# A change to a kernel

A Trainium2 kernel in raw Bass. Each change is traced through the code before it is run; then its result is given, and at the end why.

## The inputs

The reference program's inputs, by name, type and shape:

~~~text
L0_attn_x: float32 [8, 256, 128]
L0_attn_W_q: float32 [128, 128]
L0_attn_W_k: float32 [128, 128]
L0_attn_W_v: float32 [128, 128]
L0_attn_W_o: float32 [128, 128]
L0_ffn_gate_w: float32 [8, 128]
L0_ffn_shared_gate: float32 [256, 128]
L0_ffn_shared_up: float32 [256, 128]
L0_ffn_shared_down: float32 [128, 256]
L0_ffn_r_gate: float32 [8, 256, 128]
L0_ffn_r_up: float32 [8, 256, 128]
L0_ffn_r_down: float32 [8, 128, 256]
~~~

## The kernel

This version passes the check below. Parts that the changes do not touch are left out, as marked.

~~~python
from contextlib import ExitStack
import concourse.bass as bass
from concourse import mybir
from concourse.alu_op_type import AluOpType as ALU
import numpy as np
ACT = mybir.ActivationFunctionType
AX = mybir.AxisListType
F32 = mybir.dt.float32
BF16 = mybir.dt.bfloat16
I32 = mybir.dt.int32
U32 = mybir.dt.uint32
P = 128
D = 128
B, L = 8, 256
H, DH = 16, 8
F = 256
E = 8
N = B * L
TILES = N // P
CHUNK = 4
CHUNKS = TILES // CHUNK
# ... lines 22 to 25 left out
KROWS = 64
MCOL = 6 * DH
QUADS = H // 4
def build(nc, x_in, wqkv_in, wo_in, wgate_in, shgu_in, shdn_in, rgu_in, rdn_in, tab_in, tabb_in, out):
    ctx = ExitStack()
    with ctx:
        def sb(name, shape, dt):
            return ctx.enter_context(nc.sbuf_tensor(name, shape, dt))
# ... lines 34 to 39 left out
        wo = sb("wo", [D, D], F32)
# ... lines 41 to 47 left out
        ident = tab[:, 0:P]
# ... lines 49 to 52 left out
        before = tab[:, o + 16:o + 80].rearrange("p (e f) -> p e f", e=E)
        eminus8 = tab[:, o + 80:o + 88]
        tile_no = tab[:, o + 88:o + 88 + SLOT_TILES]
        identb = tabb[:, 0:P]
# ... lines 57 to 99 left out
        stats2 = sb("stats2", [P, 2, 6], F32)
        meanvar2 = sb("meanvar2", [P, 2, 2, 2], F32)
        rstd2 = sb("rstd2", [P, 2, 2], F32)
        xn2 = sb("xn2", [P, 2, 2, D], F32)
        xnT2 = sb("xnT2", [D, 2, L], F32)
        rc = sb("rc", [P, 2, 2 * D], F32)
# ... lines 106 to 125 stand in the diff
        ln_stats, ln_rstd, xn_ready = sem("ln_stats"), sem("ln_rstd"), sem("xn_ready")
        xT_filled, xT_copied = sem("xT_filled"), sem("xT_copied")
        lgT_filled, lgT_copied, lg_filled, lg_copied = (sem(n) for n in ("lgT_filled", "lgT_copied", "lg_filled", "lg_copied"))
        top_ready, tanh_ready, score_ready, onehot_ready = (sem(n) for n in ("top_ready", "tanh_ready", "score_ready", "onehot_ready"))
# ... lines 130 to 133 left out
        xgs_ready = sem("xgs_ready")
        gT_filled, gT_copied, gu_filled, rsilu, rh_ready = (sem(n) for n in ("gT_filled", "gT_copied", "gu_filled", "rsilu", "rh_ready"))
        hT_filled, hT_copied, ry_filled, ys_ready, ys_stored = (sem(n) for n in ("hT_filled", "hT_copied", "ry_filled", "ys_ready", "ys_stored"))
        gathered = sems("gathered", TILES)
# ... lines 138 to 145 stand in the diff
        roped, rotated, part1, rem_ready, part2, part3, vx_ready = (sem(n) for n in ("roped", "rotated", "part1", "rem_ready", "part2", "part3", "vx_ready"))
        s_filled, s_reduced, m_split = sem("s_filled"), sem("s_reduced"), sem("m_split")
        st_filled, exp_done, pv_done, pv_copied = sem("st_filled"), sem("exp_done"), sem("pv_done"), sem("pv_copied")
        o_ready = sem("o_ready")
        def wait_apart(eng, s, value):
            eng.wait_ge(s, value)
            if not isinstance(value, int):
                eng.sem_inc(waited, 1)
        class Steps:
            def __init__(self, eng, s):
                self.eng, self.s, self.n, self.moved = eng, s, 0, 0
            def link(self, ins):
                ins.then_inc(self.s, 1)
                self.n += 1
                wait_apart(self.eng, self.s, self.n + self.moved)
            def loop(self, i, start, step, body, per, turns):
                first = self.n
                self.moved = (i - start) * (per // step)
                body()
                assert self.n == first + per, self.n - first
                self.n, self.moved = first + per * turns, 0
        PAR = 2
        FIRST_LOOPED, END_LOOPED = 2, B - 3 - (B - 3 - 2) % PAR
        class Turn:
            def __init__(self, i, u, looped):
                self.i, self.u, self.v, self.looped = i, u, 1 - u, looped
                has = lambda k: looped or 0 <= i + k < B
# ... lines 173 to 179 stand in the diff
            with eng.Fori(FIRST_LOOPED // PAR, END_LOOPED // PAR) as w:
                i = w * PAR
                def body():
                    for k in range(PAR):
# ... lines 184 to 191 left out
        def routed(eng, turn, first):
            def run(j):
                turn(j, j % 2, lambda k: 0 <= j + k < SLOT_TILES and j + k >= 0)
            for j in range(first, RLOOP[0]):
# ... lines 196 to 203 left out
        def _(sp):
# ... lines 205 to 218 left out
            sp.dma_start(wo[:], wo_in).then_inc(aw_loaded, 16)
# ... lines 220 to 227 left out
            ov = out.rearrange("(c i p) d -> c p i d", p=P, i=CHUNK)
            for c in range(CHUNKS):
                sp.wait_ge(ffn_added, TILES + (c + 1) * CHUNK)
                sp.dma_start(ov[c], x[:, c * CHUNK:(c + 1) * CHUNK, :]).then_inc(out_stored, 16)
            sp.wait_ge(out_stored, 16 * CHUNKS)
        @block.gpsimd
        def _(pool):
            g = nc.gpsimd
            st = Steps(pool, pool_step)
            g.memset(neghalf[:], -0.5).then_inc(consts_set, 1)
            pool.wait_ge(consts_set, 1)
            def ffn_rstd(n):
                for c in range(CHUNKS):
                    pool.wait_ge(ln_stats, n * CHUNKS + c + 1)
                    s = slice(c * CHUNK, (c + 1) * CHUNK)
                    st.link(g.tensor_scalar_add(rstd[:, s], meanvar[:, s, 1], EPS))
# ... lines 244 to 273 left out
                    g.indirect_dma_start(
                        yg[:, i, :], None, ys_dram, bass.IndirectOffsetOnAxis(ap=slot[:, i:i + 1], axis=0),
                        bounds_check=SLOT_TILES * P - 1, oob_is_err=False).then_inc(gathered[i], 16)
            ffn_rstd(0)
# ... lines 278 to 321 stand in the diff
                    vd = vx[v][:, t].rearrange("p (f s g) c -> p f s g c", f=2, s=2)
                    for k in range(2):
# ... lines 324 to 353 stand in the diff
            stage(1)
            gather(1)
        @block.scalar
        def _(act):
            a = nc.scalar
            def ffn(n):
                for c in range(CHUNKS):
                    act.wait_ge(xT_filled, n * CHUNKS + c + 1)
                    a.copy(xnT[:, c * 512:(c + 1) * 512], bank[c % 2][:]).then_inc(xT_copied, 1)
                def silu(c):
# ... lines 364 to 366 left out
                    for k in range(2):
                        ins = a.activation(sgate[:, k, :], bank[2 + k][:], ACT.Silu)
# ... lines 369 to 371 left out
                a.activation(tanh_half[:], top[:], ACT.Tanh, scale=0.5).then_inc(tanh_ready, 1)
                act.wait_ge(score_ready, n + 1)
                for i in range(TILES):
                    a.activation(xs[:, i, :], xn[:, i, :], ACT.Copy, scale=score[:, i:i + 1]).then_inc(xs_ready, 1)
# ... lines 376 to 378 left out
                def copy_gT(j, u):
                    act.wait_ge(gT_filled, j + (r + 1))
                    a.copy(xgT[:, u, :], bank[u][:, 0:P]).then_inc(gT_copied, 1)
                def turn(j, u, has):
                    if has(1):
# ... lines 384 to 386 left out
                        a.activation(rsg[:, 1 - u, :], bank[3 - u][:, 0:F], ACT.Silu).then_inc(rsilu, 1)
                    if has(3):
                        copy_gT(j + 3, 1 - u)
                    if has(0):
# ... lines 391 to 393 left out
                        a.copy(rhT[:, u, :, :].rearrange("p k s -> p (k s)"), bank[4 + u][:, 0:2 * P]).then_inc(hT_copied, 1)
                copy_gT(0, 0)
                copy_gT(1, 1)
                routed(act, turn, -1)
            def turn(T):
# ... lines 399 to 444 stand in the diff
        @block.vector
        def _(dve):
            v_ = nc.vector
            st = Steps(dve, dve_step)
            def normalise(o_, x_, mv, r_):
                return v_.tensor_scalar(o_, x_, mv, r_, ALU.subtract, ALU.mult)
            def ffn(n):
                def ln(c):
                    dve.wait_ge(ln_rstd, n * CHUNKS + c + 1)
                    for i in range(c * CHUNK, (c + 1) * CHUNK):
                        ins = normalise(xn[:, i, :], x[:, i, :], meanvar[:, i, 0:1], rstd[:, i:i + 1])
                        ins.then_inc(xn_ready, 1)
                for c in range(CHUNKS):
                    if n == 0:
                        dve.wait_ge(x_loaded[c], 16)
                    else:
                        dve.wait_ge(emptied["wo"], 2 * c + 2)
                    for i in range(c * CHUNK, (c + 1) * CHUNK):
                        ins = v_.bn_stats(stats[:, i, :], x[:, i, :])
                    st.link(ins)
                    for i in range(c * CHUNK, (c + 1) * CHUNK):
                        ins = v_.bn_aggr(meanvar[:, i, :], stats[:, i, :])
# ... lines 467 to 471 left out
                v_.tensor_copy(lgT[:], bank[7][:]).then_inc(lgT_copied, 1)
                dve.wait_ge(lg_filled, n + 1)
                src = bank[0][:].rearrange("p (c g k) -> p g c k", c=4, g=4)[:, :, :, 0:E]
                st.link(v_.tensor_copy(lg[:].rearrange("p (g c) e -> p g c e", g=4), src))
                lg_all = lambda a_: a_[:].unsqueeze(2).to_broadcast([P, TILES, E])
                v_.tensor_reduce(top[:], lg[:], AX.X, ALU.max).then_inc(top_ready, 1)
                dve.wait_ge(top_ready, n + 1)
                st.link(v_.tensor_tensor(is_top[:], lg[:], lg_all(top), ALU.is_equal))
                em8 = eminus8.unsqueeze(1).to_broadcast([P, TILES, E])
                st.link(v_.tensor_tensor(is_top[:], is_top[:], em8, ALU.mult))
                st.link(v_.tensor_reduce(first_top[:], is_top[:], AX.X, ALU.min))
                st.link(v_.tensor_tensor(onehot[:], em8, lg_all(first_top), ALU.is_equal))
                v_.tensor_copy(onehotb[:], onehot[:]).then_inc(onehot_ready, 1)
                dve.wait_ge(tanh_ready, n + 1)
                v_.tensor_scalar(score[:], tanh_half[:], 0.5, 0.5, ALU.mult, ALU.add).then_inc(score_ready, 1)
                def shared_hidden(c):
                    k0 = n * CHUNKS + c
                    dve.wait_ge(ssilu, 2 * k0 + 2)
                    dve.wait_ge(su_filled, k0 + 1)
                    if k0 >= 2:
                        dve.wait_ge(sy_filled, k0 - 1)
                    st.link(v_.tensor_tensor(sh[:, c % 2, 0, :], sgate[:, 0, :], bank[4][:], ALU.mult))
                    v_.tensor_tensor(sh[:, c % 2, 1, :], sgate[:, 1, :], bank[5][:], ALU.mult).then_inc(sh_ready, 1)
                def shared_add(c):
# ... lines 496 to 498 left out
                    v_.scalar_tensor_tensor(out=xc, in0=bank[6][:], scalar=0.5, in1=xc, op0=ALU.mult, op1=ALU.add).then_inc(sy_added, 1)
                dve.wait_ge(rank_filled, n + 1)
                rank = bank[7][:, 0:(TILES + 1) * E].rearrange("p (i e) -> p i e", e=E)
                st.link(v_.tensor_copy(total[:], rank[:, TILES, :]))
                st.link(v_.tensor_tensor(over[:], total[:].unsqueeze(2).to_broadcast([P, E, 16]),
                                         steps128.unsqueeze(1).to_broadcast([P, E, 16]), ALU.is_gt))
                st.link(v_.tensor_reduce(etiles[:], over[:], AX.X, ALU.add))
                st.link(v_.tensor_tensor(etb[:], before, etiles[:].unsqueeze(1).to_broadcast([P, E, E]), ALU.mult))
                st.link(v_.tensor_reduce(estart[:], etb[:], AX.X, ALU.add))
                st.link(v_.tensor_scalar(estart128[:], estart[:], float(P), None, ALU.mult))
                st.link(v_.tensor_tensor(slot8[:], rank[:, 0:TILES, :], estart128[:].unsqueeze(1).to_broadcast([P, TILES, E]), ALU.add))
                st.link(v_.tensor_tensor(slot8[:], slot8[:], onehot[:], ALU.mult))
                st.link(v_.tensor_reduce(slotf[:], slot8[:], AX.X, ALU.add))
                v_.tensor_copy(slot[:], slotf[:]).then_inc(slot_ready, 1)
                st.link(v_.tensor_tensor(eend[:], estart[:], etiles[:], ALU.add))
                st.link(v_.tensor_tensor(ended[:], eend[0:1, :].unsqueeze(1).to_broadcast([1, SLOT_TILES, E]),
                                         tile_no[0:1, :].unsqueeze(2).to_broadcast([1, SLOT_TILES, E]), ALU.is_le))
                st.link(v_.tensor_reduce(expertf[:], ended[:], AX.X, ALU.add))
                st.link(v_.tensor_scalar(expertf[:], expertf[:], float(E - 1), None, ALU.min))
# ... lines 518 to 524 left out
                def turn(j, u, has):
                    if has(1):
# ... lines 527 to 529 left out
                        v_.tensor_tensor(rh[:, 1 - u, :], rsg[:, 1 - u, :], bank[3 - u][:, F:2 * F], ALU.mult).then_inc(rh_ready, 1)
                    if has(-1):
                        dve.wait_ge(ry_filled, j + r)
                        v_.tensor_copy(ys[:, bass.ds(j - 1, 1), :].rearrange("p a d -> p (a d)"), bank[6 + (1 - u)][:, 0:D]).then_inc(ys_ready, 1)
# ... lines 534 to 536 left out
            def add_experts(n, i0, i1):
                if i0 == 0:
                    dve.wait_ge(sy_added, CHUNKS * (n + 1))
                for i in range(i0, i1):
                    dve.wait_ge(gathered[i], 16 * (n + 1))
# ... lines 542 to 555 stand in the diff
                    dve.wait_ge(filled[name], i + 3)
                    if T.from_(-1):
                        dve.wait_ge(rotated, 2 * (i + 1) + t + 1)
                    qk = sbank[t][:, 0:2 * D]
                    pairs, turned, sn = (a_.rearrange("p (r two) -> p r two", two=2) for a_ in (qk, rs[:, t, :], sin[:, t, :]))
                    v_.tensor_tensor(rc[:, t, :], qk, cos[:, t, :], ALU.mult)
                    v_.tensor_tensor(turned[:, :, 0], pairs[:, :, 1], sn[:, :, 0], ALU.mult)
                    v_.tensor_tensor(turned[:, :, 1], pairs[:, :, 0], sn[:, :, 1], ALU.mult).then_inc(roped, 1)
                    if T.from_(0):
                        dve.wait_ge(vx_ready, i + 1)
                    v_.tensor_copy(vstage[:, u, t, :], sbank[t][:, 2 * D:3 * D]).then_inc(emptied[name], 1)
                def tile(t, w=1):
# ... lines 568 to 612 stand in the diff
        @block.tensor
        def _(pe):
            t_ = nc.tensor
            def mm(o_, l, r, start=True, stop=True, **k):
                return t_.matmul(o_, l, r, start=start, stop=stop, **k)
            def ffn(n):
                if n == 0:
                    pe.wait_ge(tab_loaded, 32)
                else:
                    pe.wait_ge(emptied["wo"], B)
                    pe.wait_ge(exp_done, 16 * B)
                for c in range(CHUNKS):
# ... lines 625 to 627 left out
                    for i in range(CHUNK):
                        ins = t_.transpose(bank[c % 2][:, i * P:(i + 1) * P], xn[:, c * CHUNK + i, :], ident)
# ... lines 630 to 632 left out
                for c in range(CHUNKS):
                    pe.wait_ge(xT_copied, n * CHUNKS + c + 1)
                    ins = mm(bank[7][32 * c:32 * c + 32, :], wgate[:], xnT[:, c * 512:(c + 1) * 512])
                ins.then_inc(lgT_filled, 1)
                def shared_gate(c):
                    k0 = n * CHUNKS + c
                    if k0:
                        pe.wait_ge(ssilu, 2 * k0)
                    for k in range(2):
                        ins = mm(bank[2 + k][:], shgu[:, k * P:(k + 1) * P], xnT[:, c * 512:(c + 1) * 512])
                    ins.then_inc(sg_filled, 1)
                def shared_up(c):
                    k0 = n * CHUNKS + c
                    if k0:
                        pe.wait_ge(sh_ready, k0)
                    for k in range(2):
                        ins = mm(bank[4 + k][:], shgu[:, F + k * P:F + (k + 1) * P], xnT[:, c * 512:(c + 1) * 512])
                    ins.then_inc(su_filled, 1)
                def shared_down(c):
                    k0 = n * CHUNKS + c
                    pe.wait_ge(sh_ready, k0 + 1)
                    if k0:
                        pe.wait_ge(sy_added, k0)
                    for i in range(CHUNK):
                        for k in range(2):
                            ins = mm(bank[6][:, i * P:(i + 1) * P], sh[:, c % 2, k, i * P:(i + 1) * P], shdn[:, k, :],
# ... lines 659 to 662 left out
                for c in range(4):
                    ins = t_.transpose(bank[0][:, c * P:(c + 1) * P], lgT[:, c * P:(c + 1) * P], ident)
# ... lines 665 to 667 left out
                rank = bank[7][:, 0:(TILES + 1) * E]
                oh = onehotb[:]
                mm(rank[:, 0:TILES * E], upper, oh.rearrange("p i e -> p (i e)"), stop=False, skip_group_check=True)
                for i in range(TILES):
                    w = TILES - i
                    ins = mm(rank[:, (i + 1) * E:].rearrange("p (i e) -> p i e", e=E), onesb,
                             oh[:, i:i + 1, :].to_broadcast([P, w, E]), start=False, stop=(i == TILES - 1), skip_group_check=True)
# ... lines 675 to 684 left out
                def turn_g(j, u):
# ... lines 686 to 688 left out
                    t_.transpose(bank[u][:, 0:P], xgs[:, u, :], ident).then_inc(gT_filled, 1)
                def turn(j, u, has):
                    if has(1):
                        ex = t_.value_load(expert[0:1, bass.ds(j + 1, 1)], min_val=0, max_val=E - 1)
# ... lines 693 to 695 left out
                        mm(bank[3 - u][:], xgT[:, 1 - u, :], rgu[:, bass.ds(ex * (2 * F), 2 * F)]).then_inc(gu_filled, 1)
                    if has(3):
                        turn_g(j + 3, 1 - u)
                    if has(0):
                        pe.wait_ge(rh_ready, j + (r + 1))
                        for k in range(2):
                            ins = t_.transpose(bank[4 + u][:, k * P:(k + 1) * P], rh[:, u, k * P:(k + 1) * P], ident)
                        ins.then_inc(hT_filled, 1)
                    if has(-1):
                        v = 1 - u
                        ex = t_.value_load(expert[0:1, bass.ds(j - 1, 1)], min_val=0, max_val=E - 1)
# ... lines 707 to 709 left out
                        for k in range(2):
                            ins = mm(bank[6 + v][:, 0:D], rhT[:, v, k, :], rdn[:, bass.ds(ex * (2 * D) + k * D, D)], start=(k == 0), stop=(k == 1))
# ... lines 712 to 715 left out
            def turn(T):
                i, u, v = T.i, T.u, T.v
                def work_bank(name):
                    at = uses.index(name)
                    for back in range(2, 3 * len(uses), 2):
                        before_ = uses[(at - back) % len(uses)]
                        seq = i - (back - at + len(uses) - 1) // len(uses) + lag[before_]
                        if T.looped or 0 <= seq < B:
# ... lines 724 to 825 stand in the diff
                pe.wait_ge(s_, SLOT_TILES)
            attention(pe, turn)
            ffn(1)
TAB_COLS = P + 1024 + 88 + SLOT_TILES
TABB_COLS = 3 * P
def tables():
    f = np.float32
    freqs = np.exp((-np.log(10000.0)).astype(f) * np.arange(0, DH, 2, dtype=f) / f(DH)).astype(f)
    angle = (np.arange(L, dtype=f)[:, None] * freqs).astype(f)
    cos = np.tile(np.repeat(np.cos(angle), 2, axis=1), (1, 2 * H)).reshape(2, P, 2 * D).transpose(1, 0, 2).reshape(P, 4 * D)
    signed = np.stack([-np.sin(angle), np.sin(angle)], axis=-1).reshape(L, DH)
    sin = np.tile(signed, (1, 2 * H)).reshape(2, P, 2 * D).transpose(1, 0, 2).reshape(P, 4 * D)
# ... lines 838 to 842 left out
def kernel(L0_attn_x, L0_attn_W_q, L0_attn_W_k, L0_attn_W_v, L0_attn_W_o, L0_ffn_gate_w, L0_ffn_shared_gate,
# ... lines 844 to 852 left out
    arrays = {
        "x": np.reshape(L0_attn_x, (N, D)),
        "wqkv": cols(L0_attn_W_q, L0_attn_W_k, L0_attn_W_v),
        "wo": np.transpose(L0_attn_W_o),
# ... lines 857 to 870 left out
    return np.reshape(r.results[0]["out_x"], (B, L, D))
~~~

## The check

Each version is built for the chip and then run in the instruction-level simulator with its race detector on. The run must end, and the outputs must be finite and agree with the reference within bounds. A version can fail by a data race, a semaphore race, a deadlock, NaN or inf, wrong values, a read of memory that it has not written, or a refusal by the build. The simulator fills memory that was never written with NaN and refuses most reads of bytes that still belong to an earlier tile.

## Change 1, to the kernel above

~~~diff
--- before.py
+++ after.py
@@ -106,20 +106,20 @@
         rs = sb("rs", [P, 2, 2 * D], F32)
         rot = sb("rot", [P, 2, 2 * D], F32)
         rem = sb("rem", [P, 2, 2 * D], F32)
-        parts = [[sb(f"parts{u}{t}", [P, 2, H, KROWS], BF16) for t in range(2)] for u in range(2)]
+        parts = [sb(f"parts{u}", [P, 2, 2, H, KROWS], BF16) for u in range(2)]
         qT = [sb(f"qT{u}", [P, H // 2, L], BF16) for u in range(2)]
         kT = [sb(f"kT{u}", [P, H // 2, 2, L], BF16) for u in range(2)]
         vstage = sb("vstage", [P, 2, 2, D], F32)
         vx = [sb(f"vx{u}", [P, 2, H, 32], F32) for u in range(2)]
         negmax = sb("negmax", [P, 2, 2, H], F32)
-        mrem = sb("mrem", [P, 2, H], F32)
+        mrem = sb("mrem", [P, 2, H // 2], F32)
         probs = sb("probs", [P, 8, 2 * L], F32)
         pvs = sb("pvs", [P, 2, L], F32)
         rden = sb("rden", [P, 16, 2], F32)
         oatt = sb("oatt", [P, 2, D], F32)
         oT = sb("oT", [D, L], F32)
         bank = [ctx.enter_context(nc.psum_tensor(f"bank{i}", [P, 512], F32)) for i in range(8)]
-        work, sbank, stbank, pvbank = bank[0:2], bank[2:4], bank[4:6], bank[6:8]
+        work, sbank, stbank, pvbank = bank[0:2], bank[2:4], bank[4:7], bank[7]
         x_loaded = sems("x_loaded", CHUNKS)
         tab_loaded, shw_loaded, rw_loaded, aw_loaded = (sem(n) for n in ("tab_loaded", "shw_loaded", "rw_loaded", "aw_loaded"))
         consts_set, zeros_set, zeros_stored = sem("consts_set"), sem("zeros_set"), sem("zeros_stored")
@@ -138,8 +138,8 @@
         ffn_added, out_stored = sem("ffn_added"), sem("out_stored")
         waited = sem("waited")
         dve_step, pool_step = sem("dve_step"), sem("pool_step")
-        uses = ["q0", "k0", "q1", "k1", "back", "oT", "wo", "xT", "qm0", "qm1"]
-        lag = dict(q0=1, k0=1, q1=1, k1=1, back=-1, oT=-1, wo=-1, xT=3, qm0=1, qm1=1)
+        uses = ["back", "qa", "ka", "mb", "oT", "wo", "xT", "qb", "kb", "ma"]
+        lag = dict(back=-1, qa=1, ka=1, mb=0, oT=-1, wo=-1, xT=3, qb=1, kb=1, ma=1)
         filled = {n: sem("filled_" + n) for n in uses + ["qkv0", "qkv1"]}
         emptied = {n: sem("emptied_" + n) for n in uses + ["qkv0", "qkv1"]}
         a_stats, a_rstd, a_xn = sem("a_stats"), sem("a_rstd"), sem("a_xn")
@@ -173,7 +173,11 @@
                 self.e, self.m, self.pr, self.nx, self.f = (has(k) for k in (0, 1, 2, 3, -1))
             def from_(self, first):
                 return self.looped or self.i >= first
-        MADE = [0, 0, 0, 1, 3, 4, 6, 7, 9, 10, 12, 13, 15, 16, 16, 16]
+        HH = H // 2
+        def st_bank(u, h):
+            return (h + u) % 3
+        def st_before(u, h):
+            return next(d for d in range(1, H) if st_bank(u if d <= h else 1 - u, (h - d) % H) == st_bank(u, h))
         def attention(eng, turn, steps=None, per=0):
             for i in range(-3, FIRST_LOOPED):
                 turn(Turn(i, i % PAR, False))
@@ -278,44 +282,45 @@
             for u in range(2):
                 g.memset(kT[u][:].bitcast(F32), 0.0).then_inc(consts_set, 1)
                 g.memset(vx[u][:], 0.0).then_inc(consts_set, 1)
-                for t in range(2):
-                    g.memset(parts[u][t][:].bitcast(F32), 0.0).then_inc(consts_set, 1)
-            pool.wait_ge(consts_set, 9)
+                g.memset(parts[u][:].bitcast(F32), 0.0).then_inc(consts_set, 1)
+            pool.wait_ge(consts_set, 7)
             for u in range(2):
                 v5 = vx[u][:].rearrange("p t (f s g) c -> p (t f) s g c", f=2, s=2)
                 for s_ in range(2):
                     g.memset(v5[:, :, s_, :, 16 + s_:17 + s_], 1.0).then_inc(consts_set, 1)
-                for t in range(2):
-                    g.memset(parts[u][t][:, 1, :, MCOL:MCOL + 3], 1.0).then_inc(consts_set, 1)
+                g.memset(parts[u][:, :, 1, :, MCOL:MCOL + 3], 1.0).then_inc(consts_set, 1)
             scatter(0)
             stage(0)
             gather(0)
             def turn(T):
                 i, u, v = T.i, T.u, T.v
-                def split_max(t):
-                    wait_apart(pool, s_reduced, 16 * (i + 1) + 8 * t + 8)
-                    mc = [parts[v][t][:, 0, :, MCOL + k] for k in range(3)]
-                    st.link(g.tensor_copy(mc[0], negmax[:, v, t, :]))
-                    st.link(g.tensor_tensor(mrem[:, t, :], negmax[:, v, t, :], mc[0], ALU.subtract))
-                    st.link(g.tensor_copy(mc[1], mrem[:, t, :]))
-                    g.tensor_tensor(mc[2], mrem[:, t, :], mc[1], ALU.subtract).then_inc(m_split, 1)
+                def split_max(half):
+                    w, h0, unit = (u, HH, 2 * i + 1) if half == 0 else (v, 0, 2 * i + 2)
+                    wait_apart(pool, s_reduced, 8 * unit + 8)
+                    m = negmax[:, w, :, h0:h0 + HH]
+                    mc = [parts[w][:, :, 0, h0:h0 + HH, MCOL + k] for k in range(3)]
+                    st.link(g.tensor_copy(mc[0], m))
+                    st.link(g.tensor_tensor(mrem[:], m, mc[0], ALU.subtract))
+                    st.link(g.tensor_copy(mc[1], mrem[:]))
+                    g.tensor_tensor(mc[2], mrem[:], mc[1], ALU.subtract).then_inc(m_split, 1)
                 def rotate(t):
-                    if T.from_(0):
-                        wait_apart(pool, filled["qm1"], i + 1)
-                    g.memset(parts[u][t][:, 0, :, MCOL:MCOL + 3], 0.0)
+                    if t == 0:
+                        if T.from_(0):
+                            wait_apart(pool, filled["mb"], i + 1)
+                        g.memset(parts[u][:, :, 0, :, MCOL:MCOL + 3], 0.0)
                     wait_apart(pool, roped, 2 * (i + 2) + t + 1)
                     g.tensor_tensor(rot[:, t, :], rc[:, t, :], rs[:, t, :], ALU.add).then_inc(rotated, 1)
                 def remainder(t):
                     wait_apart(pool, part1, 2 * (i + 2) + t + 1)
                     r3 = lambda a: a[:, t, :].rearrange("p (q h d) -> p (q h) d", q=2, h=H)
-                    flat = parts[u][t][:].rearrange("p q h c -> p (q h) c")
+                    flat = parts[u][:, t].rearrange("p q h c -> p (q h) c")
                     g.tensor_tensor(r3(rem), r3(rot), flat[:, :, 2 * DH:3 * DH], ALU.subtract).then_inc(rem_ready, 1)
                 def third(t):
                     wait_apart(pool, part2, 2 * (i + 2) + t + 1)
                     for q, at in ((0, 3), (1, 0)):
                         ins = g.tensor_tensor(
-                            parts[u][t][:, q, :, at * DH:(at + 1) * DH], rem[:, t, q * D:(q + 1) * D].rearrange("p (h d) -> p h d", h=H),
-                            parts[u][t][:, q, :, 5 * DH:6 * DH], ALU.subtract)
+                            parts[u][:, t, q, :, at * DH:(at + 1) * DH], rem[:, t, q * D:(q + 1) * D].rearrange("p (h d) -> p h d", h=H),
+                            parts[u][:, t, q, :, 5 * DH:6 * DH], ALU.subtract)
                     ins.then_inc(part3, 1)
                 def values(t):
                     vs = vstage[:, v, t, :].rearrange("p (f s g d) -> p f s g d", f=2, s=2, g=4)
@@ -324,30 +329,28 @@
                         ins = g.tensor_copy(vd[:, :, k, :, k * DH:(k + 1) * DH], vs[:, :, k])
                     if t == 1:
                         ins.then_inc(vx_ready, 1)
-                if T.pr:
-                    rotate(0)
-                    rotate(1)
                 if T.m:
                     wait_apart(pool, emptied["qkv1"], i + 2)
                     if T.from_(1):
                         wait_apart(pool, pv_done, 4 * i)
                     values(0)
                     values(1)
+                if T.e:
+                    split_max(0)
                 if T.pr:
+                    rotate(0)
+                    rotate(1)
                     remainder(0)
                     remainder(1)
+                    third(0)
+                if T.m:
+                    split_max(1)
+                if T.pr:
+                    third(1)
                 if T.nx:
                     wait_apart(pool, a_stats, i + 4)
                     st.link(g.tensor_scalar_add(rstd2[:, v, :], meanvar2[:, v, :, 1], EPS))
                     g.tensor_tensor(rstd2[:, v, :], rstd2[:, v, :], neghalf[:, 0:2], ALU.pow).then_inc(a_rstd, 1)
-                if T.pr:
-                    third(0)
-                if T.m:
-                    split_max(0)
-                if T.pr:
-                    third(1)
-                if T.m:
-                    split_max(1)
             attention(pool, turn, st, 2 * (1 + 6))
             ffn_rstd(1)
             scatter(1)
@@ -399,46 +402,47 @@
                 i, u, v = T.i, T.u, T.v
                 def exponentials(h):
                     act.wait_ge(st_filled, 16 * i + h + 1)
-                    if T.from_(2) or (T.i == 1) or h >= 8:
+                    if T.from_(1) or h >= 8:
                         act.wait_ge(pv_done, 4 * i + (h // 4 - 1))
-                    a.activation(probs[:, h % 8, :], stbank[h % 2][:], ACT.Exp, scale=float(DH) ** -0.5).then_inc(exp_done, 1)
-                def copy_keys(t):
-                    name = f"k{t}"
+                    a.activation(probs[:, h % 8, :], stbank[st_bank(u, h)][:], ACT.Exp, scale=float(DH) ** -0.5).then_inc(exp_done, 1)
+                def copy_keys(half):
+                    name = ("ka", "kb")[half]
                     act.wait_ge(filled[name], i + 2)
-                    src = work[uses.index(name) % 2][:].bitcast(BF16).rearrange("p (r s) -> p r s", r=8)
+                    src = work[uses.index(name) % 2][:].bitcast(BF16).rearrange("p (r s) -> p r s", r=4)
                     for k in range(2):
-                        ins = a.copy(kT[v][64 * k:64 * k + 64, :, k, t * P:(t + 1) * P], src[64 * k:64 * k + 64])
+                        ins = a.copy(kT[v][64 * k:64 * k + 64, 4 * half:4 * half + 4, k, :], src[64 * k:64 * k + 64])
                     ins.then_inc(emptied[name], 1)
                 def part(t, rows, src, into, ready, done):
                     act.wait_ge(ready, 2 * (i + 2) + t + 1)
                     if ready is rotated and T.from_(0):
-                        act.wait_ge(filled["qm1"], i + 1)
+                        act.wait_ge(filled["mb"], i + 1)
                     for q in range(2):
                         part_of = src[:, t, q * D:(q + 1) * D].rearrange("p (h d) -> p h d", h=H)
-                        dst = parts[u][t][:, q, :, 0:MCOL].rearrange("p h (s d) -> p h s d", s=6)[:, :, into[q], :]
+                        dst = parts[u][:, t, q, :, 0:MCOL].rearrange("p h (s d) -> p h s d", s=6)[:, :, into[q], :]
                         ins = a.copy(dst, part_of.unsqueeze(2).to_broadcast([P, H, rows, DH]))
                     ins.then_inc(done, 1)
                 first = lambda t: part(t, 3, rot, (slice(0, 6, 2), slice(1, 4)), rotated, part1)
                 second = lambda t: part(t, 2, rem, (slice(1, 6, 4), slice(4, 6)), rem_ready, part2)
-                for s_ in range(16):
-                    if T.m and s_ < 2:
-                        copy_keys(s_)
-                    if T.e:
-                        exponentials(s_)
-                    if s_ == 2 and T.f:
-                        act.wait_ge(pv_done, 4 * i)
-                        a.copy(pvs[:].rearrange("p f s -> p (f s)"), pvbank[v][:]).then_inc(pv_copied, 1)
-                    if s_ == 6 and T.f:
-                        act.wait_ge(filled["oT"], i)
-                        a.copy(oT[:], work[1][:, 0:L]).then_inc(emptied["oT"], 1)
-                    if s_ == 11 and T.nx:
-                        act.wait_ge(filled["xT"], i + 4)
-                        a.copy(xnT2[:, v, :], work[1][:, 0:L]).then_inc(emptied["xT"], 1)
-                    if T.pr:
-                        if s_ in (4, 5):
-                            first(s_ - 4)
-                        if s_ in (7, 9):
-                            second((s_ - 7) // 2)
+                for half in range(2):
+                    for s_ in range(HH):
+                        if T.e:
+                            exponentials(HH * half + s_)
+                        if (half, s_) == (0, 1) and T.f:
+                            act.wait_ge(pv_done, 4 * i)
+                            a.copy(pvs[:].rearrange("p f s -> p (f s)"), pvbank[:]).then_inc(pv_copied, 1)
+                        if (half, s_) == (1, 2) and T.f:
+                            act.wait_ge(filled["oT"], i)
+                            a.copy(oT[:], work[0][:, 0:L]).then_inc(emptied["oT"], 1)
+                        if (half, s_) == (1, 7) and T.nx:
+                            act.wait_ge(filled["xT"], i + 4)
+                            a.copy(xnT2[:, v, :], work[0][:, 0:L]).then_inc(emptied["xT"], 1)
+                        if half and T.pr:
+                            if s_ < 2:
+                                first(s_)
+                            if s_ in (3, 4):
+                                second(s_ - 3)
+                    if T.m:
+                        copy_keys(half)
             ffn(0)
             attention(act, turn)
             ffn(1)
@@ -542,14 +546,17 @@
                     v_.scalar_tensor_tensor(out=x[:, i, :], in0=yg[:, i, :], scalar=0.5, in1=x[:, i, :], op0=ALU.mult, op1=ALU.add).then_inc(ffn_added, 1)
             def turn(T):
                 i, u, v = T.i, T.u, T.v
-                def q_copy(name, t):
-                    dve.wait_ge(filled[name], i + 2)
-                    v_.tensor_copy(qT[v][:, :, t * P:(t + 1) * P],
-                                   work[uses.index(name) % 2][:].bitcast(BF16).rearrange("p (r s) -> p r s", r=8)).then_inc(emptied[name], 1)
-                def maxima(k):
-                    dve.wait_ge(s_filled, 16 * (i + 1) + k + 1)
-                    t, pair = k // 8, k % 8
-                    v_.tensor_reduce(negmax[:, v, t, 2 * pair:2 * pair + 2], sbank[k % 2][:].rearrange("p (a s) -> p a s", a=2),
+                def copy_queries(name):
+                    w, seq = (u, i) if name == "mb" else (v, i + 1)
+                    h0 = 0 if name[1] == "a" else 4
+                    dve.wait_ge(filled[name], seq + 1)
+                    v_.tensor_copy(qT[w][:, h0:h0 + 4, :].rearrange("p r s -> p (r s)"),
+                                   work[uses.index(name) % 2][:].bitcast(BF16)).then_inc(emptied[name], 1)
+                def maxima(half, k):
+                    w, h0, unit = (u, HH, 2 * i + 1) if half == 0 else (v, 0, 2 * i + 2)
+                    dve.wait_ge(s_filled, 8 * unit + k + 1)
+                    pair, t = k // 2, k % 2
+                    v_.tensor_reduce(negmax[:, w, t, h0 + 2 * pair:h0 + 2 * pair + 2], sbank[k % 2][:].rearrange("p (a s) -> p a s", a=2),
                                      AX.X, ALU.max, negate=True).then_inc(s_reduced, 1)
                 def rope(t):
                     name = f"qkv{t}"
@@ -568,45 +575,49 @@
                     return x[:, bass.ds(t, w), :].rearrange("p a d -> p (a d)")
                 if not T.looped and i < 0:
                     add_experts(0, *((0, 4), (4, 10), (10, 16))[i + 3])
-                for s_ in range(16):
-                    if s_ < 2:
+                def divide():
+                    dve.wait_ge(filled["back"], i)
+                    bk = work[uses.index("back") % 2][:]
+                    st.link(v_.reciprocal(rden[:], bk.rearrange("p (x c) -> p x c", x=16)[:, :, 16:18]))
+                    bk = bk.rearrange("p (x g c) -> p x g c", x=4, g=4)
+                    ov = oatt[:].rearrange("p t (f s g d) -> p (t f) s g d", f=2, s=2, g=4)
+                    rv = rden[:].rearrange("p (x g) s -> p x g s", x=4)
+                    for k in range(2):
+                        ins = v_.tensor_tensor(ov[:, :, k], bk[:, :, :, k * DH:(k + 1) * DH],
+                                               rv[:, :, :, k].unsqueeze(3).to_broadcast([P, 4, 4, DH]), ALU.mult)
+                    ins.then_inc(emptied["back"], 1)
+                for half in range(2):
+                    for s_ in range(HH):
+                        if (T.m if half else T.e):
+                            maxima(half, s_)
+                        if (half, s_) == (0, 4) and T.f:
+                            divide()
+                        if (half, s_) == (1, 2) and T.nx:
+                            dve.wait_ge(a_rstd, i + 4)
+                            for t in range(2):
+                                ins = normalise(xn2[:, v, t, :], tile(2 * (i + 3) + t), meanvar2[:, v, t, 0:1], rstd2[:, v, t:t + 1])
+                                ins.then_inc(a_xn, 1)
+                        if (half, s_) == (1, 6) and T.f:
+                            dve.wait_ge(filled["wo"], i)
+                            v_.tensor_tensor(tile(2 * (i - 1), 2), work[1][:, 0:L], tile(2 * (i - 1), 2), ALU.add).then_inc(emptied["wo"], 1)
+                    if T.m:
+                        copy_queries(("qa", "qb")[half])
+                    if half == 0:
+                        if T.e:
+                            copy_queries("mb")
                         if T.pr:
-                            rope(s_)
-                        if T.m:
-                            q_copy(f"q{s_}", s_)
-                    if T.m:
-                        for k in range(MADE[s_ - 1] if s_ else 0, MADE[s_]):
-                            maxima(k)
-                    if s_ == 3 and T.f:
-                        dve.wait_ge(filled["back"], i)
-                        st.link(v_.reciprocal(rden[:], work[0][:].rearrange("p (x c) -> p x c", x=16)[:, :, 16:18]))
-                        bk = work[0][:].rearrange("p (x g c) -> p x g c", x=4, g=4)
-                        ov = oatt[:].rearrange("p t (f s g d) -> p (t f) s g d", f=2, s=2, g=4)
-                        rv = rden[:].rearrange("p (x g) s -> p x g s", x=4)
-                        for s2 in range(2):
-                            ins = v_.tensor_tensor(ov[:, :, s2], bk[:, :, :, s2 * DH:(s2 + 1) * DH],
-                                                   rv[:, :, :, s2].unsqueeze(3).to_broadcast([P, 4, 4, DH]), ALU.mult)
-                        ins.then_inc(emptied["back"], 1)
-                    if s_ == 6 and T.nx:
-                        dve.wait_ge(ffn_added, 2 * (i + 3) + 2)
-                        for t in range(2):
-                            ins = v_.bn_stats(stats2[:, t, :], tile(2 * (i + 3) + t))
-                        st.link(ins)
-                        for t in range(2):
-                            ins = v_.bn_aggr(meanvar2[:, v, t, :], stats2[:, t, :])
-                        ins.then_inc(a_stats, 1)
-                    if s_ == 9 and T.nx:
-                        dve.wait_ge(a_rstd, i + 4)
-                        for t in range(2):
-                            ins = normalise(xn2[:, v, t, :], tile(2 * (i + 3) + t), meanvar2[:, v, t, 0:1], rstd2[:, v, t:t + 1])
-                            ins.then_inc(a_xn, 1)
-                    if s_ == 8 and T.f:
-                        dve.wait_ge(filled["wo"], i)
-                        v_.tensor_tensor(tile(2 * (i - 1), 2), work[0][:, 0:L], tile(2 * (i - 1), 2), ALU.add).then_inc(emptied["wo"], 1)
-                    if s_ == 11 and T.m:
-                        q_copy("qm0", 0)
-                if T.m:
-                    q_copy("qm1", 1)
+                            rope(0)
+                            rope(1)
+                        if T.nx:
+                            dve.wait_ge(ffn_added, 2 * (i + 3) + 2)
+                            for t in range(2):
+                                ins = v_.bn_stats(stats2[:, t, :], tile(2 * (i + 3) + t))
+                            st.link(ins)
+                            for t in range(2):
+                                ins = v_.bn_aggr(meanvar2[:, v, t, :], stats2[:, t, :])
+                            ins.then_inc(a_stats, 1)
+                    elif T.m:
+                        copy_queries("ma")
             ffn(0)
             attention(dve, turn, st, 2 * 2)
             ffn(1)
@@ -724,102 +735,103 @@
                             pe.wait_ge(emptied[before_], seq + 1)
                             break
                     return work[at % 2]
-                def parts_turned(name, t, q):
-                    w = work_bank(name)[:].bitcast(BF16)
-                    for k in range(H // 2):
-                        ins = t_.transpose(w[:, k * P:(k + 1) * P],
-                                           parts[v][t][:, q, 2 * k:2 * k + 2, :].rearrange("p a c -> p (a c)"), identb)
+                def turn_parts(name):
+                    w = u if name == "mb" else v
+                    q, h0 = int(name[0] == "k"), 0 if name[1] == "a" else HH
+                    to = work_bank(name)[:].bitcast(BF16)
+                    for pair in range(4):
+                        for t in range(2):
+                            h = h0 + 2 * pair
+                            at = (2 * pair + t) * P
+                            ins = t_.transpose(to[:, at:at + P], parts[w][:, t, q, h:h + 2, :].rearrange("p a c -> p (a c)"), identb)
                     ins.then_inc(filled[name], 1)
-                def scores(k):
-                    t, pair = k // 8, k % 8
+                def scores(half, k):
+                    w, h0, unit = (u, 4, 2 * i + 1) if half == 0 else (v, 0, 2 * i + 2)
                     if k == 0:
-                        for name in ("q0", "k0", "k1"):
-                            pe.wait_ge(emptied[name], i + 2)
-                    if k == 8:
-                        pe.wait_ge(emptied["q1"], i + 2)
-                    if k < 2 and T.pr:
+                        for name in (("qb", "kb"), ("qa", "ka"))[half]:
+                            pe.wait_ge(emptied[name], i + 1 + half)
+                    if k < 2 and half and T.pr:
                         pe.wait_ge(emptied[f"qkv{k}"], i + 3)
-                    elif T.from_(0) or k >= 2:
-                        pe.wait_ge(s_reduced, 16 * (i + 1) + (k - 1))
-                    mm(sbank[k % 2][:], qT[v][:, pair, t * P:(t + 1) * P],
-                       kT[v][:, pair, :, :].rearrange("p a s -> p (a s)")).then_inc(s_filled, 1)
+                    elif k >= 2 or half == 0 or T.from_(0):
+                        pe.wait_ge(s_reduced, 8 * unit + (k - 1))
+                    pair, t = k // 2, k % 2
+                    mm(sbank[k % 2][:], qT[w][:, h0 + pair, t * P:(t + 1) * P],
+                       kT[w][:, h0 + pair, :, :].rearrange("p a s -> p (a s)")).then_inc(s_filled, 1)
                 def scores_t(h):
-                    if h == 0:
-                        for name in ("qm0", "qm1"):
-                            pe.wait_ge(emptied[name], i + 1)
-                    if T.from_(1) or h >= 2:
-                        pe.wait_ge(exp_done, 16 * i + (h - 1))
+                    if h % HH == 0:
+                        pe.wait_ge(emptied[("ma", "mb")[h // HH]], i + 1)
+                    back = st_before(u, h)
+                    if T.from_(1) or h >= back:
+                        pe.wait_ge(exp_done, 16 * i + (h - back + 1))
                     for k in range(2):
-                        ins = mm(stbank[h % 2][:, k * L:(k + 1) * L], kT[u][:, h // 2, h % 2, k * P:(k + 1) * P], qT[u][:, h // 2, :])
+                        ins = mm(stbank[st_bank(u, h)][:, k * L:(k + 1) * L], kT[u][:, h // 2, h % 2, k * P:(k + 1) * P], qT[u][:, h // 2, :])
                     ins.then_inc(st_filled, 1)
-                def values(k):
-                    if k == 0:
-                        pe.wait_ge(vx_ready, i + 1)
-                        if T.from_(2):
-                            pe.wait_ge(pv_copied, i - 1)
-                    pe.wait_ge(exp_done, 16 * i + 4 * k + 4)
-                    half, sub = k // 2, k % 2
-                    for c in range(2):
-                        for g in range(4):
-                            h = 4 * k + g
-                            first = sub == 0 and c == 0
-                            ins = mm(pvbank[u][32 * g:32 * g + 32, half * L:(half + 1) * L], vx[u][:, c, h, :],
-                                     probs[:, h % 8, c * L:(c + 1) * L], start=first, stop=(sub == 1 and c == 1))
-                    ins.then_inc(pv_done, 1)
+                def values(k, c):
+                    if c == 0:
+                        if k == 0:
+                            pe.wait_ge(vx_ready, i + 1)
+                            if T.from_(1):
+                                pe.wait_ge(pv_copied, i)
+                        pe.wait_ge(exp_done, 16 * i + 4 * k + 4)
+                    f_, s2 = k // 2, k % 2
+                    for g in range(4):
+                        h = 4 * k + g
+                        ins = mm(pvbank[32 * g:32 * g + 32, f_ * L:(f_ + 1) * L], vx[u][:, c, h, :],
+                                 probs[:, h % 8, c * L:(c + 1) * L], start=(s2 == 0 and c == 0), stop=(s2 == 1 and c == 1))
+                    if c == 1:
+                        ins.then_inc(pv_done, 1)
                 def project(t):
                     if t == 0:
                         pe.wait_ge(emptied["xT"], i + 3)
-                    if T.from_(0):
+                    if T.e:
                         pe.wait_ge(s_reduced, 16 * (i + 1))
                     mm(sbank[t][:, 0:3 * D], xnT2[:, u, t * P:(t + 1) * P], wqkv[:]).then_inc(filled[f"qkv{t}"], 1)
-                if T.pr:
-                    project(0)
-                    project(1)
-                for s_ in range(16):
-                    if T.m and s_ < 2:
-                        if s_ == 0:
+                for half in range(2):
+                    for s_ in range(HH):
+                        if T.e:
+                            scores_t(HH * half + s_)
+                            if s_ in (5, 6):
+                                values(2 * half, s_ - 5)
+                        if (T.m if half else T.e):
+                            scores(half, s_)
+                        if (half, s_) == (0, 3) and T.f:
+                            w = work_bank("back")
+                            pe.wait_ge(pv_copied, i)
+                            for c in range(4):
+                                ins = t_.transpose(w[:, c * P:(c + 1) * P], pvs[:, c % 2, (c // 2) * P:(c // 2 + 1) * P], ident)
+                            ins.then_inc(filled["back"], 1)
+                        if (half, s_) == (1, 1) and T.f:
+                            w = work_bank("oT")
+                            pe.wait_ge(emptied["back"], i)
+                            for t in range(2):
+                                ins = t_.transpose(w[:, t * P:(t + 1) * P], oatt[:, t, :], ident)
+                            ins.then_inc(filled["oT"], 1)
+                        if (half, s_) == (1, 4) and T.f:
+                            w = work_bank("wo")
+                            pe.wait_ge(emptied["oT"], i)
+                            for t in range(2):
+                                ins = mm(w[:, t * P:(t + 1) * P], oT[:, t * P:(t + 1) * P], wo[:])
+                            ins.then_inc(filled["wo"], 1)
+                        if (half, s_) == (1, 6) and T.nx:
+                            w = work_bank("xT")
+                            pe.wait_ge(a_xn, 2 * (i + 3) + 2)
+                            for t in range(2):
+                                ins = t_.transpose(w[:, t * P:(t + 1) * P], xn2[:, v, t, :], ident)
+                            ins.then_inc(filled["xT"], 1)
+                    if T.m:
+                        if half == 0:
                             pe.wait_ge(part3, 2 * (i + 1) + 2)
-                        parts_turned(f"q{s_}", s_, 0)
-                        parts_turned(f"k{s_}", s_, 1)
+                        turn_parts(("qa", "qb")[half])
+                        turn_parts(("ka", "kb")[half])
+                    if (T.m if half else T.e):
+                        pe.wait_ge(m_split, 2 * i + half + 2)
+                        turn_parts(("mb", "ma")[half])
                     if T.e:
-                        scores_t(s_)
-                    if T.e and s_ in (5, 9, 13):
-                        values(s_ // 4 - 1)
-                    if s_ == 3 and T.f:
-                        w = work_bank("back")
-                        pe.wait_ge(pv_copied, i)
-                        for c in range(4):
-                            ins = t_.transpose(w[:, c * P:(c + 1) * P], pvs[:, c % 2, (c // 2) * P:(c // 2 + 1) * P], ident)
-                        ins.then_inc(filled["back"], 1)
-                    if T.m:
-                        for k in range(MADE[s_ - 1] if s_ else 0, MADE[s_]):
-                            scores(k)
-                    if s_ == 6 and T.f:
-                        w = work_bank("oT")
-                        pe.wait_ge(emptied["back"], i)
-                        for t in range(2):
-                            ins = t_.transpose(w[:, t * P:(t + 1) * P], oatt[:, t, :], ident)
-                        ins.then_inc(filled["oT"], 1)
-                    if s_ == 8 and T.f:
-                        w = work_bank("wo")
-                        pe.wait_ge(emptied["oT"], i)
-                        for t in range(2):
-                            ins = mm(w[:, t * P:(t + 1) * P], oT[:, t * P:(t + 1) * P], wo[:])
-                        ins.then_inc(filled["wo"], 1)
-                    if s_ == 11 and T.nx:
-                        w = work_bank("xT")
-                        pe.wait_ge(a_xn, 2 * (i + 3) + 2)
-                        for t in range(2):
-                            ins = t_.transpose(w[:, t * P:(t + 1) * P], xn2[:, v, t, :], ident)
-                        ins.then_inc(filled["xT"], 1)
-                    if s_ == 11 and T.m:
-                        pe.wait_ge(m_split, 2 * (i + 1) + 1)
-                        parts_turned("qm0", 0, 0)
-                if T.m:
-                    pe.wait_ge(m_split, 2 * (i + 1) + 2)
-                    parts_turned("qm1", 1, 0)
-                if T.e:
-                    values(3)
+                        values(2 * half + 1, 0)
+                        values(2 * half + 1, 1)
+                    if half == 0 and T.pr:
+                        project(0)
+                        project(1)
             ffn(0)
             pe.wait_ge(aw_loaded, 32)
             for s_ in (gT_copied, rh_ready, hT_copied, ys_ready):
~~~

### Trace

**Step 1. Hunks in order.**
- Buffers: `parts` becomes two tensors `[P, 2, 2, H, KROWS]`, with the row tile inside. `mrem` is `[P, 2, H // 2]`. `stbank` takes banks 4 to 6 and `pvbank` takes bank 7.
- `uses`/`lag`: new names and order for the two work banks.
- `MADE` goes; `HH`, `st_bank` and `st_before` come.
- Pool: memset counts, `split_max(half)`, `rotate`, and a new order of the turn's pieces.
- ACT: key copies by half, three-bank exponentials, pieces moved to `(half, s_)`.
- DVE: `copy_queries`, `maxima(half, k)`, `divide`, layer-norm statistics and normalise moved.
- PE: `turn_parts`, `scores`, `scores_t`, `values`, `project` redistributed over two halves.

**Step 2. Shapes and setup counts.** `consts_set` receives `neghalf` 1, then per `u` kT, vx and parts: 1 + 2*3 = 7, matching `wait_ge(consts_set, 7)`.
- `mc[k]` is `[P, 2, 8]`, the same as `negmax[:, w, :, h0:h0 + HH]` and `mrem`.
- A work bank viewed as BF16 has 1024 columns. `at = (2 * pair + t) * P` ends at 7*128 + 128 = 1024. The `r=4` key view is `[64, 4, 256]`, like its destination.
- Pool's operands here are all SBUF, so the rule that GpSimd cannot touch PSUM holds.

**Step 3. Unit arithmetic.** Heads 0..7 of batch j are unit 2j, made in turn j-1 half 1. Heads 8..15 are unit 2j+1, made in turn j half 0.
- Turn -1 half 1: unit 0, `s_filled` 1..8, and Pool wants `8 * unit + 8` = 8.
- Turn 0 half 0: unit 1, `s_filled` 9..16, and Pool wants 16.
- `m_split` waits `2 * i + half + 2`: turn -1 half 1 gives 1, turn 0 half 0 gives 2, turn 0 half 1 gives 3. One increment per split makes these exact.

**Step 4. Does reusing `parts[u]` for batch i+2 overwrite batch i's maxima?** Batch i's last reader is `mb`, in turn i half 0. Pool runs `split_max(0)` before `rotate`, whose memset waits `filled["mb"]` at i+1. ACT's `first` also has `act.wait_ge(filled["mb"], i + 1)`. Those two waits cover it.

**Step 5. Are the three ST banks and the single PV bank protected?** For even u, heads 0..15 use banks 0,1,2,0,... and head 15 uses 0. For odd u, head 0 uses bank 1 and head 1 uses bank 2.
- Entering turn 1, head 0 needs bank 1, last used by head 13 of turn 0. `st_before` tries d=1 (head 15, bank 0), d=2 (head 14, bank 2), then d=3 (head 13, bank 1). The wait is 16 + 0 - 3 + 1 = 14, which is head 13's exponential.
- `pvbank` is restarted behind `pv_copied` >= i, and the ACT copy follows `pv_done` 4*i. Its two column halves run one after the other, so the second `start` clears bits only after the first group has finished.

**Step 6. The startup turns.** With `has = lambda k: looped or 0 <= i + k < B`:
- Turn -3 has only `nx`.
- Turn -2 has `pr` and `nx`.
- Turn -1 has `m`, `pr` and `nx`.

Turn -3: DVE half 0 publishes `a_stats` = 1. Pool makes `a_rstd` = 1. DVE at `(1, 2)` waits `a_rstd` >= 1 and proceeds.

Turn -2: DVE does `rope(0)`, `rope(1)` and the statistics. Pool rotates, takes remainders after ACT's `first`, runs `third` after ACT's `second`, then raises `a_rstd` to 2. ACT reaches its `xT` copy only at `(1, 7)`, after `second`. Nothing Pool needs there lies behind DVE's wait for `a_rstd` 2. This turn runs.

**Step 7. The order around `a_rstd` once `m` is set.** Pool's new order ends:
`third(0)`; `if T.m: split_max(1)`; `if T.pr: third(1)`; `if T.nx: wait_apart(pool, a_stats, i + 4)` ... `.then_inc(a_rstd, 1)`.
The old order had the `a_rstd` block before both `split_max` calls; now it comes after `split_max(1)`.

`split_max(1)` begins with `wait_apart(pool, s_reduced, 8 * unit + 8)`, so it needs all eight `maxima(1, k)` of this turn.

DVE's half 1 issues `maxima(half, s_)` at each `s_`, and at `(half, s_) == (1, 2) and T.nx` issues `dve.wait_ge(a_rstd, i + 4)`. At that point only `maxima(1, 0)` to `maxima(1, 2)` are queued; five more lie behind the wait.

Does turn -1 have a count left over from earlier turns? It asks for `a_rstd` >= 3. Turns -3 and -2 supply 2. The only printed increment is Pool's own, once per `nx` turn, so the third must come from Pool in turn -1.

By hand, turn -1:
- PE fills `qa` and `ka` after `part3` = 2, projects, then issues `scores(1, 0)`, `scores(1, 1)` and `scores(1, 2)`.
- DVE reduces three of them: `s_reduced` = 3. It then stops at `a_rstd` >= 3 with `a_rstd` = 2.
- Pool finishes `third(0)` and stops in `split_max(1)` at `s_reduced` >= 8.
- PE can issue `scores(1, 3)` and `scores(1, 4)`, whose waits are 8*0 + 2 and 8*0 + 3. `scores(1, 5)` wants 4 and stops.

Pool waits for DVE's `maxima(1, 3)` to `maxima(1, 7)`. DVE, taking its stream in order, waits for Pool's rstd. Neither can move, and no other engine raises either semaphore in the printed lines.

**Step 8. Does anything earlier stop the run?** Turn -1's `project` overwrites `sbank` last read by turn -2's rope. It waits `emptied["xT"]` >= 2. That xT needed `a_xn` = 4 from DVE instructions issued behind that rope, so a chain exists. The `T.e` guard on `s_reduced` is off, and no scores exist yet. Where `rotated` is used as a wait in `rope`, its count `2 * (i + 1) + t + 1` at turn -1 is t + 1, already reached in turn -2. No earlier fault appears.

**Step 9. Weighing.** The cycle needs no particular timing: it lies in the program order of two engines, in turn -1, where `m` and `nx` first hold together. It would recur in every later turn with both flags. Shapes, counts and bank reuse check out where printed. The forecast is a hang: Pool at `split_max(1)`, DVE at the `a_rstd` wait.

Verdict before the run: it deadlocks (chance of passing: 3 in 100).

### Result

The version deadlocked.

~~~text
DeadlockException: Deadlock detected!
simulate(): machine quiescent with 45 timeline(s) still parked — deadlock:
  core 0 I-1981: parked on SemWait { wait: SyncWait { sync_type: semaphore, id: 198, ant_name: Some("a_rstd"), wait_mode: sem_ge_imm, wait_value: Some(3), wait_reg: None }, receive_overhead_ns: 7 }
[cut]
~~~

## Trying a fix

Step 7 found this fault: the parked wait on `a_rstd` for 3 is DVE's `i + 4` in turn -1. The rest of the list is cut. Pool must raise `a_rstd` before `split_max(1)`; placing it before `third(0)` restores its old place after the remainders.

~~~diff
--- before.py
+++ after.py
@@ -343,4 +343,9 @@
                     remainder(0)
                     remainder(1)
+                if T.nx:
+                    wait_apart(pool, a_stats, i + 4)
+                    st.link(g.tensor_scalar_add(rstd2[:, v, :], meanvar2[:, v, :, 1], EPS))
+                    g.tensor_tensor(rstd2[:, v, :], rstd2[:, v, :], neghalf[:, 0:2], ALU.pow).then_inc(a_rstd, 1)
+                if T.pr:
                     third(0)
                 if T.m:
@@ -348,8 +353,4 @@
                 if T.pr:
                     third(1)
-                if T.nx:
-                    wait_apart(pool, a_stats, i + 4)
-                    st.link(g.tensor_scalar_add(rstd2[:, v, :], meanvar2[:, v, :, 1], EPS))
-                    g.tensor_tensor(rstd2[:, v, :], rstd2[:, v, :], neghalf[:, 0:2], ALU.pow).then_inc(a_rstd, 1)
             attention(pool, turn, st, 2 * (1 + 6))
             ffn_rstd(1)
~~~

DVE raises `a_stats` at the end of half 0, so Pool can answer before DVE's `(1, 2)` wait. Pool's remainders need only ACT's `first`, which runs by `(1, 1)`, so no new cycle appears. The links per turn remain seven, matching the 14 passed to `attention`. The remaining risk is a race or wrong value in the untested three-bank scores or single PV bank; their printed counts agree. Chance of passing: 87 in 100.

The patched version passed the check.

The pass confirms that Pool's `a_rstd` block ahead of `third(0)` and `split_max(1)` cures the deadlock and opens no second one in the simulator; the patched version was not run on a chip. It gives up the change's late place for that block, so `third(0)` now also stands behind the `a_stats` wait. The rest of the new schedule stays. Its counts and bank reuse passed only together, so no single hunk is proven.

## Why change 1 failed

The rule comes from the code: a wait must not stand ahead, in its engine's stream, of the increments that the awaited engine needs first. Before the change, the `a_rstd` block stood ahead of both `split_max` calls, which kept DVE's later maxima out of its way.

A chip would hang too (not run): the engines have their own instruction streams and synchronise only through semaphores, as the Trainium skill's architecture page states.

The trace in hindsight. The forecast was right. Step 7 decided it, and holds: the moved `a_rstd` block behind `split_max(1)`, against DVE's wait at `(1, 2)`. The result settles that turns -3 and -2 run, as step 6 argued, since the parked value is 3 and not 2. The pass of the patched version, in the simulator only, also supports the counts and bank reuse of steps 2 to 5. No step needed a left-out line, though step 7 limits its claim about the semaphores to printed ones.

To carry over. When a change reorders pieces within several engines' loop bodies, list for each wait that moved, or whose awaited increment moved, what its producer must first receive, directly or through other engines, and check that none of those increments stands behind the wait itself. Do this for each combination of flags that a turn can have; here turn -1 is the first in which `m` and `nx` both hold.
